# A change to a kernel

A Trainium2 kernel in raw Bass. Each change is traced through the code before it is run; then its result is given, and at the end why.

## The inputs

From the reference program:

~~~python
kernel_name = 'mk_seq_preln_d1_jaxref_r4_368b89'
~~~

The reference program's inputs, by name, type and shape:

~~~text
L0_attn_hidden_states: float32 [16, 1024, 256]
L0_attn_in_proj_w: float32 [1024, 256]
L0_attn_conv_w: float32 [512, 4]
L0_attn_conv_b: float32 [512]
L0_attn_x_proj_w: float32 [96, 512]
L0_attn_dt_proj_w: float32 [512, 64]
L0_attn_dt_proj_b: float32 [512]
L0_attn_A_log: float32 [512, 16]
L0_attn_D: float32 [512]
L0_attn_out_proj_w: float32 [256, 512]
L0_ffn_ln1_weight: float32 [256]
L0_ffn_ln1_bias: float32 [256]
L0_ffn_ln2_weight: float32 [256]
L0_ffn_ln2_bias: float32 [256]
L0_ffn_qkv_weight: float32 [512, 256]
L0_ffn_proj_weight: float32 [256, 256]
L0_ffn_router_weight: float32 [256, 8]
L0_ffn_moe_w1: float32 [8, 256, 1024]
L0_ffn_moe_w2: float32 [8, 1024, 256]
~~~

## The kernel

This version passes the check below. Parts that the changes do not touch are left out, as marked.

~~~python
from contextlib import ExitStack
import concourse.bass as bass
from concourse import mybir
F32 = mybir.dt.float32
BF16 = mybir.dt.bfloat16
I32 = mybir.dt.int32
ALU = mybir.AluOpType
ACT = mybir.ActivationFunctionType
AXX = mybir.AxisListType.X
P = 128
S, L, H = 16, 1024, 256
TOKENS = S * L
DI, NS, R, TAPS = 512, 16, 64, 4
CH = DI // P
KH = H // P
T = 512
TB = T // P
HALVES = L // T
EPS = 1e-5
# ... lines 20 to 26 stand in the diff
    def sb(self, name, shape, dtype=F32):
        return self.ctx.enter_context(self.nc.sbuf_tensor(self.prefix + name, shape, dtype))
    def ps(self, name, shape, dtype=F32):
        return self.ctx.enter_context(self.nc.psum_tensor(self.prefix + name, shape, dtype))
    def sem(self, name):
        return self.ctx.enter_context(self.nc.semaphore(self.prefix + name))
def count(block, per_block, done):
    b, half = block
    return b * (HALVES * per_block) + (half * per_block + done)
def wait(eng, sem, value):
    if isinstance(value, int) and value <= 0:
        return
    eng.wait_ge(sem, value)
def wait_apart(eng, sem, value, passed):
    if isinstance(value, int) and value <= 0:
# ... lines 42 to 48 stand in the diff
    POSITIONS = UNITS * PC
    RING = 4
    POOL_UNITS = [u for u in range(UNITS) if u % 5 in (1, 3)]
# ... lines 52 to 61 stand in the diff
            REST, REST, ("dt", 0, 1), ("out", 0, 4), ("dt", 1, 1), ("out", 1, 4), ("dt", 2, 1), REST, ("dt", 3, 1),
            REST, REST, ("z", 0, KH), ("z", 1, KH), ("z", 2, KH), ("z", 3, KH), REST, REST, REST, REST]
# ... lines 64 to 72 left out
    for kind, i, n in SIDE:
# ... lines 74 to 96 left out
    with ExitStack() as ctx:
        al = Allocator(nc, ctx, "m_")
        sb, sem = al.sb, al.sem
# ... lines 100 to 108 left out
        ident = sb("ident", [P, P])
# ... lines 110 to 135 left out
        h = sb("h", [P, RING, PC, T])
# ... lines 137 to 150 stand in the diff
        act_passed = sem("act_passed")
        x_loaded = sem("x_loaded")
# ... lines 153 to 179 left out
        summed = sem("summed")
# ... lines 181 to 188 stand in the diff
        def after(q):
            return (q[0], q[1] + 1) if q[1] < HALVES - 1 else (q[0] + 1, 0)
# ... lines 191 to 206 left out
        def _(sp):
            def wait_then(sem_, value):
                wait_apart(sp, sem_, value, sp_passed)
            def load_x(q):
                if not first(q):
                    wait_then(ln_done, count(q, 1, 0))
                sp.dma_start(xin[:], x_blocks[q[0], q[1]]).then_inc(x_loaded, 16)
# ... lines 214 to 219 left out
            def store_rows(q):
                wait_then(prep_taken, count(q, PREPS, prep_done("dbl", 0)))
                sp.dma_start(rows_bc[q[1], 0], dbl[96:96 + NS, q[1]]).then_inc(rows_stored, 16)
                sp.dma_start(rows_bc[q[1], 1], dbl[R:R + NS, q[1]]).then_inc(rows_stored, 16)
            def load_b(q, u):
# ... lines 225 to 227 left out
                sp.dma_start(bb[:, u % RING], rows_bc[q[1], 0, u % NS].partition_broadcast(P)).then_inc(b_loaded[u % RING], 16)
            def load_c(q, k):
# ... lines 230 to 234 left out
                sp.dma_start(cb[:, k % 2], rows_bc[q[1], 1, POOL_UNITS[k] % NS].partition_broadcast(P)).then_inc(c_loaded[k % 2], 16)
            load_x((0, 0))
            for dst, src in ((w_in[:], w["in_T"].rearrange("(k p) e -> p k e", p=P)),
# ... lines 238 to 242 left out
                sp.dma_start(dst, src).then_inc(s_weights, 16)
            sp.wait_ge(s_const, 7)
            w_xT = w["x_T"].rearrange("(c p) e -> p c e", p=P)
# ... lines 246 to 252 stand in the diff
            def body(b, last):
                for half in range(HALVES):
                    q = (b, half)
                    ends = last and half == HALVES - 1
                    for u in range(UNITS):
                        if u + RING - 1 < UNITS or not ends:
                            load_b(*unit_at(q, u + RING - 1))
                        to, later = unit_at(q, u + 2)
                        if later in POOL_UNITS and not (ends and to is not q):
                            load_c(to, POOL_UNITS.index(later))
                        if first(q) and u + 1 in POOL_UNITS and u == 0:
                            load_c(q, 0)
                        if u == 0 and not last:
# ... lines 266 to 273 stand in the diff
                            store_result(before(q))
            sequences(sp, body)
            g = (S - 1, HALVES - 1)
# ... lines 277 to 287 stand in the diff
            nc.gpsimd.memset(ident[:], 0.0).then_inc(s_const, 1)
# ... lines 289 to 292 left out
            nc.gpsimd.affine_select(out=ident[:], in_=ident[:], compare_op=ALU.not_equal, fill=1.0,
                                    base=0, pattern=[[-1, P]], channel_multiplier=1).then_inc(s_const, 1)
            for part, row in enumerate((0, 32, 64)):
                pool.wait_ge(s_const, 8 + part)
                nc.gpsimd.affine_select(out=pick[:], in_=pick[:], compare_op=ALU.not_equal, fill=1.0,
                                        base=-row, pattern=[[-1, NS], [0, P]], channel_multiplier=1).then_inc(s_const, 1)
            def inverse_deviation(q):
                wait(pool, stats_done, count(q, 2, 2))
                wait(pool, ln_done, count(q, 1, 0))
                nc.gpsimd.tensor_tensor(rstd[:], moments[:, :, 1], eps[:], ALU.add).then_inc(rstd_done, 1)
                nc.gpsimd.tensor_tensor(shift[:], moments[:, :, 0], minus_one[:], ALU.mult).then_inc(rstd_done, 1)
# ... lines 304 to 306 left out
                nc.gpsimd.tensor_tensor(shift[:], shift[:], rstd[:], ALU.mult).then_inc(rstd_done, 1)
            def du_part(q, part):
                cs = slice(part * PC, (part + 1) * PC)
                wait(pool, delta_done, count(q, CH, (part + 1) * PC))
                nc.gpsimd.tensor_tensor(du[:, q[1], cs], delta[:, q[1], cs], xc[:, q[1], cs], ALU.mult).then_inc(du_done, 1)
# ... lines 312 to 335 left out
            def body(b, last):
                for half in range(HALVES):
                    q = (b, half)
                    ends = last and half == HALVES - 1
                    for u in range(UNITS):
                        if u in DU_AT and not ends:
                            du_part(after(q), DU_AT.index(u))
                        if u + 2 < UNITS or not ends:
                            make_dbu(*unit_at(q, u + 2))
                        to, earlier = unit_at(q, u - 1)
                        if earlier in POOL_UNITS and not (first(q) and u == 0):
                            weigh_state(to, earlier)
                        if u == STATS_AT // PC + 2 and not last:
                            inverse_deviation(after(after(q)))
# ... lines 350 to 456 left out
            def body(b, last):
                for half in range(HALVES):
                    scan_block((b, half), last and half == HALVES - 1, not last)
# ... lines 460 to 564 left out
            def body(b, last):
                for half in range(HALVES):
                    scan_block((b, half), last and half == HALVES - 1, not last)
# ... lines 568 to 576 left out
        def _(pe):
# ... lines 578 to 653 left out
            def sum_unit(q, u):
# ... lines 655 to 666 left out
                ins.then_inc(summed, 1)
# ... lines 668 to 684 left out
            def body(b, last):
                for half in range(HALVES):
                    scan_block((b, half), last and half == HALVES - 1)
# ... lines 688 to 691 left out
            for k, (kind, i) in enumerate(out_uses):
# ... lines 693 to 699 stand in the diff
    PAIR = HEADS // KV
    GROUPS = PLACES // GL
    SP2 = S // GROUPS
    ITEMS = BLOCKS * GROUPS
    COLS = GL * PAIR * S
    SEGS = COLS // S
    X_RING, RES_RING, SIDE_BANKS = 4, 3, 4
# ... lines 707 to 711 left out
    RESIDUAL, PROJ, STATS2, NORM2, ROUTER = 21, 22, 23, 24, 26
    STEPS = ITEMS + ROUTER
    def items(step, lag):
        k = step - lag
        return (k,) if 0 <= k < ITEMS else ()
    side_order = []
    for step in range(STEPS):
        for kind, lag in (("router", ROUTER), ("norm", FRONT), ("proj", PROJ), ("q", FRONT), ("kv", FRONT),
                          ("back", TURN_BACK), ("norm2", NORM2)):
            side_order += [(kind, k) for k in items(step, lag)]
    side_index = {use: n for n, use in enumerate(side_order)}
    with ExitStack() as ctx:
        al = Allocator(nc, ctx, "a_")
        sb, sem = al.sb, al.sem
# ... lines 726 to 729 left out
        ident = sb("ident", [P, P])
# ... lines 731 to 734 left out
        one = sb("one", [P, SP2])
# ... lines 736 to 747 left out
        xT = sb("xT", [P, 2, KH, SP2 * P])
# ... lines 749 to 768 left out
        n2_sb = sb("n2", [P, 2, SP2, H])
# ... lines 770 to 775 left out
        s_w = sem("weights")
        s_const = sem("const")
        cleared = sem("cleared")
        x_loaded = [sem("x_loaded%d" % r) for r in range(X_RING)]
# ... lines 780 to 804 left out
        n2_done = sem("n2_done")
# ... lines 806 to 813 stand in the diff
        def group(k):
# ... lines 815 to 819 left out
        def turns(k, ring, n=1):
            return 16 * n * (k // ring + 1)
        @block.sync
        def _(sp):
            def load_x(k):
                b, s = part(k)
                wait(sp, n1_done, k - X_RING + 1)
                sp.dma_start(xa[:, k % X_RING], x1_b[b][:, s]).then_inc(x_loaded[k % X_RING], 16)
            def place_keys(k):
# ... lines 829 to 831 left out
                for g in range(KV):
                    rows = slice(g * HD, (g + 1) * HD)
                    sp.dma_start(kx[rows, k % 2, g], kT[rows, b % 2, l]).then_inc(k_placed[k % 2], 16)
# ... lines 835 to 876 left out
        def _(pool):
# ... lines 878 to 914 left out
            def inverse_deviation_2(k):
                wait(pool, stats2_done, 2 * k + 2)
                wait(pool, n2_done, k - 1)
                nc.gpsimd.tensor_tensor(rs2[:, k % 2], moments2[:, k % 2, :, 1], eps[:], ALU.add).then_inc(rs2_done, 1)
                pool.wait_ge(rs2_done, MADE_BY_POOL_2 * k + 1)
                nc.gpsimd.tensor_tensor(rs2[:, k % 2], rs2[:, k % 2], minus_half[:], ALU.pow).then_inc(rs2_done, 1)
            def place_values(k):
                wait(pool, v_turned, k + 1)
                wait(pool, out_made, k - 1)
                for g in range(KV):
                    rows = slice(g * S, (g + 1) * S)
# ... lines 926 to 937 stand in the diff
            act.wait_ge(s_const, 8)
            def normalise(k):
                wait(act, rs_done, MADE_BY_POOL * (k + 1))
                wait(act, norm_made, k - 1)
                for s in range(SP2):
                    ins = nc.scalar.activation(n1[:, k % 2, s], xa[:, k % X_RING, s], ACT.Identity,
                                               scale=rr[:, k % 2, s:s + 1], bias=shift_n[:, k % 2, s:s + 1])
# ... lines 945 to 953 left out
            def take_q(k):
# ... lines 955 to 958 left out
                nc.scalar.activation(qT[:, b % 2, :, s], bank, ACT.Copy, scale=HD ** -0.5).then_inc(q_taken, 1)
# ... lines 960 to 1109 left out
        def _(pe):
# ... lines 1111 to 1193 left out
            for step in range(STEPS):
# ... lines 1195 to 1209 left out
                for k in items(step, TURN_BACK):
# ... lines 1211 to 1220 stand in the diff
        raw = sb("raw", [P, B, S, E])
        prob = sb("prob", [P, TILES, E])
        best = [sb("best0", [P, TILES, E]), sb("best1", [P, TILES, E])]
        work = sb("work", [P, TILES, E])
        rank = sb("rank", [P, TILES, E])
        chosen = sb("chosen", [P, TILES, E])
        top = sb("top", [P, TOPK, TILES])
# ... lines 1228 to 1267 stand in the diff
                nc.tensor.matmul(within[:, part].rearrange("p t e -> p (t e)"), earlier[:],
                                 chosen[:, part].rearrange("p t e -> p (t e)"), start=True, stop=True)
                ins = nc.tensor.matmul(total[:, part].rearrange("p t e -> p (t e)"), ones[:],
                                       chosen[:, part].rearrange("p t e -> p (t e)"), start=True, stop=True)
            ins.then_inc(counted, 1)
        @block.vector
        def _(dve):
            n = [0]
            def after_last(ins):
                n[0] += 1
                ins.then_inc(step, 1)
                dve.wait_ge(step, n[0])
            def per_token(x):
                return x.unsqueeze(2).to_broadcast([P, TILES, E])
# ... lines 1282 to 1292 stand in the diff
            after_last(tt(prob[:], prob[:], per_token(line[:]), ALU.mult))
            for k in range(TOPK):
                after_last(nc.vector.reduce_max(top[:, k], prob[:], axis=AXX))
# ... lines 1296 to 1299 left out
                if k == 0:
                    after_last(nc.vector.scalar_tensor_tensor(out=prob[:], in0=best[0][:], scalar=-2.0, in1=prob[:],
                                                              op0=ALU.mult, op1=ALU.add))
            after_last(tt(chosen[:], best[0][:], best[1][:], ALU.add))
            after_last(tt(line[:], top[:, 0], top[:, 1], ALU.add))
# ... lines 1305 to 1316 stand in the diff
            after_last(tt(rank[:], rank[:], per_expert(first_slot[:]), ALU.add))
            for k in range(TOPK):
                after_last(tt(prob[:], best[k][:], work[:], ALU.mult))
# ... lines 1320 to 1595 stand in the diff
    from concourse.bass_utils import run_bass_kernel_spmd as _run
# ... lines 1597 to 1600 left out
    arrays = {
# ... lines 1602 to 1609 left out
        "qkv_T": qkv.transpose(1, 0, 2, 3).reshape(4 * P, H).T,
        "proj_T": proj.transpose(1, 0, 2, 3).reshape(2 * P, H),
# ... lines 1612 to 1624 stand in the diff
~~~

## The check

Each version is built for the chip and then run in the instruction-level simulator with its race detector on. The run must end, and the outputs must be finite and agree with the reference within bounds. A version can fail by a data race, a semaphore race, a deadlock, NaN or inf, wrong values, a read of memory that it has not written, or a refusal by the build. The simulator fills memory that was never written with NaN and refuses most reads of bytes that still belong to an earlier tile. The race detector takes semaphore waits and drains, with what follows from them, as order. Queue order serves between TensorE's matmuls and transposes, except in the row-tile case below; on another engine it does not order a compute instruction's write after an earlier compute instruction's read, whatever the distance. It also counts as data races, when nothing orders them, two engines on one PSUM bank and 32-partition quadrant, reads included; two matmuls from different row tiles of one tiling mode into one bank and quadrant; and two Pool instructions in which different Q7 cores both read or both write the same 16 partitions, the cores being counted from each operand's start partition. A wait on an engine's compute instruction covers its earlier compute instructions. Most reads of SBUF or PSUM bytes last written under another tensor's name are refused, padding included.

## Change 1, to the kernel above

~~~diff
--- before.py
+++ after.py
@@ -20,7 +20,9 @@
 HEADS, KV, HD = 16, 8, 16
 EXPERTS, TOPK, FFN = 8, 2, 1024
 CAP = 5120
-SLOTS = EXPERTS * CAP
+SB = 256
+NB = (TOKENS * TOPK + EXPERTS * (SB - 1)) // SB
+COLS = NB * SB // P
 class Allocator:
     def __init__(self, nc, ctx, prefix):
         self.nc, self.ctx, self.prefix = nc, ctx, prefix
@@ -42,7 +44,7 @@
         return
     eng.wait_ge(sem, value)
     eng.sem_inc(passed, 1)
-def mamba_stage(nc, x, w, x1, rows_bc, slot_rows, slot_out):
+def mamba_stage(nc, x, w, x1, rows_bc):
     PASSES, SIDE_BANKS = 2, 3
     PC = CH // PASSES
     UNITS = PASSES * NS
@@ -52,10 +54,6 @@
     VECTOR_UNITS = [u for u in range(UNITS) if u not in POOL_UNITS]
     PU, VU = len(POOL_UNITS), len(VECTOR_UNITS)
     GATE_AT = 4
-    ZEROS = 1296
-    CLEARED_AT = (6, 16)
-    ROWS_CLEARED = len(CLEARED_AT) * S * HALVES * P * ZEROS // H
-    assert SLOTS <= ROWS_CLEARED <= slot_rows.shape[0]
     REST = (None, 0, 1)
     SIDE = [("xnT", 0, 1), ("xnT", 1, 1), REST, ("x", 0, KH), ("x", 1, KH), REST, ("conv", 0, TAPS), ("x", 2, KH),
             ("conv", 1, TAPS), ("x", 3, KH), ("conv", 2, TAPS), REST, ("conv", 3, TAPS), REST, REST, ("dbl", 0, CH),
@@ -137,14 +135,12 @@
         prod = sb("prod", [P, RING, PC, T])
         h_end = sb("h_end", [P, UNITS, PC])
         xres = sb("xres", [P, TB, H])
-        zeros = sb("zeros", [P, ZEROS])
         decay = al.ps("decay", [P, PC, T])
         c_bank = al.ps("c_bank", [P, T])
         y_bank = al.ps("y_bank", [P, PC, T])
         side_bank = al.ps("side", [P, SIDE_BANKS, T])
         s_weights = sem("weights")
         s_const = sem("const")
-        cleared, dump_cleared = sem("cleared"), sem("dump_cleared")
         s_a = sem("a")
         s_diag = sem("diag")
         dve_passed, sp_passed = sem("dve_passed"), sem("sp_passed")
@@ -181,8 +177,6 @@
         end_saved = sem("end_saved")
         x_blocks = x.rearrange("s (h j p) m -> s h p j m", h=HALVES, p=P)
         x1_blocks = x1.rearrange("s (h j p) m -> s h p j m", h=HALVES, p=P)
-        cleared_rows = slot_rows[0:ROWS_CLEARED, :].rearrange("r m -> (r m)").rearrange(
-            "(s h n p z) -> s h n p z", h=HALVES, n=len(CLEARED_AT), p=P, z=ZEROS)
         block = ctx.enter_context(nc.Block())
         def before(q):
             return (q[0], q[1] - 1) if q[1] else (q[0] - 1, HALVES - 1)
@@ -246,7 +240,6 @@
             for col, src in ((0, slice(0, R)), (R, slice(R + NS, R + 2 * NS)), (96, slice(R, R + NS))):
                 sp.dma_start(w_x[:, :, col:col + src.stop - src.start], w_xT[:, :, src]).then_inc(s_weights, 16)
             load_x((0, 1))
-            sp.dma_start(slot_out[SLOTS:SLOTS + P, :], zeros[:, 0:H]).then_inc(dump_cleared, 16)
             store_rows((0, 0))
             for u in range(RING - 1):
                 load_b((0, 0), u)
@@ -266,8 +259,6 @@
                             load_x(after(after(q)))
                         if u == 1 and not first(q):
                             load_residual(before(q))
-                        if u in CLEARED_AT:
-                            sp.dma_start(cleared_rows[q[0], half, CLEARED_AT.index(u)], zeros[:]).then_inc(cleared, 16)
                         if u == STORE_ROWS_AT and not ends:
                             store_rows(after(q))
                         if u == UNITS - 3 and not first(q):
@@ -277,11 +268,8 @@
             load_residual(g)
             store_result(g)
             sp.wait_ge(x1_stored, 16 * S * HALVES)
-            sp.wait_ge(cleared, 16 * len(CLEARED_AT) * S * HALVES)
-            sp.wait_ge(dump_cleared, 16)
         @block.gpsimd
         def _(pool):
-            nc.gpsimd.memset(zeros[:], 0.0)
             nc.gpsimd.memset(minus_half[:], -0.5).then_inc(s_const, 1)
             nc.gpsimd.memset(minus_one[:], -1.0).then_inc(s_const, 1)
             nc.gpsimd.memset(eps[:], EPS).then_inc(s_const, 1)
@@ -693,7 +681,7 @@
                 wait(pe, out_taken, count(before(q), OUTS, OUTS))
                 for piece in range(4):
                     fill(q, kind, i, piece, 4)
-def attention_stage(nc, x1, w, base, n2, logits):
+def attention_stage(nc, x1, w, out, n2, logits):
     PLACES = P
     BLOCKS = L // PLACES
     GL = 16
@@ -806,8 +794,8 @@
         norm2_made, norm2_taken = sem("norm2_made"), sem("norm2_taken")
         router_made, router_taken = sem("router_made"), sem("router_taken")
         x1_b = x1.rearrange("s (b p) m -> b p s m", p=P)
-        base_b = base.rearrange("s (b p) m -> b p s m", p=P)
-        n2_b = n2.rearrange("s (b p) m -> b p s m", p=P)
+        base_b = out[0:TOKENS].rearrange("(s b p) m -> b p s m", s=S, p=P)
+        n2_b = n2.rearrange("(s b p) m -> b p s m", s=S, p=P)
         block = ctx.enter_context(nc.Block())
         def part(k):
             return k // GROUPS, slice(k % GROUPS * SP2, (k % GROUPS + 1) * SP2)
@@ -926,12 +914,12 @@
                     nc.gpsimd.dma_start(vbd[rows, k % 2, g], vtr[rows, k % 2, g % 2]).then_inc(v_placed[k % 2], 16)
             pool.wait_ge(s_const, 8)
             for step in range(STEPS):
+                for k in items(step, STATS2):
+                    inverse_deviation_2(k)
                 for k in items(step, STATS):
                     inverse_deviation(k)
                 for k in items(step, VDIAG):
                     place_values(k)
-                for k in items(step, STATS2):
-                    inverse_deviation_2(k)
         @block.scalar
         def _(act):
             act.wait_ge(s_w, 16 * 4)
@@ -1211,10 +1199,12 @@
                     turn_back(k)
                 for k in items(step, NORM2):
                     turn_norm("norm2", k, n2_sb, n2_done, norm2_made)
-def routing_stage(nc, logits, slot_of, weight_of):
+def routing_stage(nc, logits, info, weight_row):
     TILES = TOKENS // P
     B = L // P
     E = EXPERTS
+    STEPS = CAP // SB
+    SCATTERS_OPEN = 16
     with ExitStack() as ctx:
         al = Allocator(nc, ctx, "r_")
         sb, sem = al.sb, al.sem
@@ -1228,40 +1218,80 @@
         line = sb("line", [P, TILES])
         kept = sb("kept", [P, TOPK, TILES])
         slot_f = sb("slot_f", [P, TOPK, TILES])
+        place = sb("place", [P, TOPK, TILES])
+        slot_of = sb("slot_of", [P, TOPK, TILES], I32)
+        entry = sb("entry", [P, TOPK, TILES, 2])
+        token_i = sb("token_i", [P, TILES], I32)
+        empty_i = sb("empty_i", [P, 1], I32)
+        empty = sb("empty", [P, COLS, 2])
         desc = sb("desc", [P, E])
-        first_slot = sb("first_slot", [P, E])
         ones = sb("ones", [P, P])
         earlier = sb("earlier", [P, P])
+        block_i = sb("block_i", [P, NB], I32)
+        step_i = sb("step_i", [P, STEPS], I32)
+        row_i = sb("row_i", [P, 1], I32)
+        block_f = sb("block_f", [P, NB])
+        step_f = sb("step_f", [P, STEPS])
+        row_f = sb("row_f", [P, 1])
+        counts = sb("counts", [P, E])
+        over = sb("over", [P, E, STEPS])
+        blocks_of = sb("blocks_of", [P, E])
+        blocks_to = sb("blocks_to", [P, E])
+        first_slot = sb("first_slot", [P, E])
+        passed_e = sb("passed_e", [P, NB, E])
+        expert_f = sb("expert_f", [P, NB])
         within = al.ps("within", [P, TILES, E])
         total = al.ps("total", [P, TILES, E])
         loaded = sem("loaded")
         const = sem("const")
+        emptied = sem("emptied")
         step = sem("step")
         exped = sem("exped")
         counted = sem("counted")
-        CONST = 3 + 2 * E
-        STEP_CHOSEN = 19
+        listed = sem("listed")
+        scattered = [sem("scattered0"), sem("scattered1")]
+        CONST = 8 + E
+        STEP_EMPTY, STEP_CHOSEN = 3, 27
         block = ctx.enter_context(nc.Block())
         @block.sync
         def _(sp):
-            sp.dma_start(raw[:], logits.rearrange("b p s e -> p b s e")).then_inc(loaded, 16)
+            sp.dma_start(raw[:], logits.rearrange("b p s e -> b p (s e)").rearrange("b p z -> p b z")).then_inc(loaded, 16)
+            sp.wait_ge(step, STEP_EMPTY)
+            sp.dma_start(info.rearrange("(p c) z -> p (c z)", p=P), empty[:].rearrange("p c z -> p (c z)")).then_inc(emptied, 16)
         @block.gpsimd
         def _(pool):
+            nc.gpsimd.memset(empty[:], 0.0).then_inc(const, 1)
+            nc.gpsimd.iota(empty_i[:], pattern=[[0, 1]], base=TOKENS, channel_multiplier=1).then_inc(const, 1)
+            nc.gpsimd.iota(token_i[:], pattern=[[P, TILES]], base=0, channel_multiplier=1).then_inc(const, 1)
+            nc.gpsimd.iota(block_i[:], pattern=[[1, NB]], base=0, channel_multiplier=0).then_inc(const, 1)
+            nc.gpsimd.iota(step_i[:], pattern=[[SB, STEPS]], base=0, channel_multiplier=0).then_inc(const, 1)
+            nc.gpsimd.iota(row_i[:], pattern=[[0, 1]], base=0, channel_multiplier=1).then_inc(const, 1)
+            for e in range(E):
+                nc.gpsimd.memset(desc[:, e:e + 1], float(E - e)).then_inc(const, 1)
             nc.gpsimd.memset(ones[:], 1.0).then_inc(const, 1)
             nc.gpsimd.memset(earlier[:], 1.0).then_inc(const, 1)
-            for e in range(E):
-                nc.gpsimd.memset(desc[:, e:e + 1], float(E - e)).then_inc(const, 1)
-                nc.gpsimd.memset(first_slot[:, e:e + 1], float(e * CAP)).then_inc(const, 1)
-            pool.wait_ge(const, 2)
+            pool.wait_ge(const, CONST)
             nc.gpsimd.affine_select(out=earlier[:], in_=earlier[:], compare_op=ALU.is_gt, fill=0.0,
                                     base=0, pattern=[[1, P]], channel_multiplier=-1).then_inc(const, 1)
+            pool.wait_ge(listed, 1)
+            pool.wait_ge(emptied, 16)
+            for n in range(TILES * TOPK):
+                tile, k = n // TOPK, n % TOPK
+                turn = n // SCATTERS_OPEN
+                if n % SCATTERS_OPEN == 0:
+                    wait(pool, scattered[turn % 2], 16 * SCATTERS_OPEN * (turn // 2))
+                nc.gpsimd.indirect_dma_start(
+                    info, bass.IndirectOffsetOnAxis(ap=slot_of[:, k, tile:tile + 1], axis=0),
+                    entry[:, k, tile], None, bounds_check=P * COLS - 1, oob_is_err=False).then_inc(scattered[turn % 2], 16)
+            for done in scattered:
+                pool.wait_ge(done, 16 * TILES * TOPK // 2)
         @block.scalar
         def _(act):
-            act.wait_ge(step, 3)
+            act.wait_ge(step, 11)
             nc.scalar.activation(prob[:], prob[:], ACT.Exp).then_inc(exped, 1)
         @block.tensor
         def _(pe):
-            pe.wait_ge(const, CONST)
+            pe.wait_ge(const, CONST + 1)
             pe.wait_ge(step, STEP_CHOSEN)
             for half in range(2):
                 part = slice(half * TILES // 2, (half + 1) * TILES // 2)
@@ -1282,11 +1312,21 @@
             def per_expert(x):
                 return x.unsqueeze(1).to_broadcast([P, TILES, E])
             tt = nc.vector.tensor_tensor
-            dve.wait_ge(const, CONST)
+            dve.wait_ge(const, CONST + 1)
+            after_last(nc.vector.tensor_copy(row_f[:], empty_i[:]))
+            after_last(nc.vector.tensor_scalar(empty[:, :, 0], empty[:, :, 0], row_f[:], None, ALU.add))
+            after_last(nc.vector.tensor_copy(row_f[:], row_i[:]))
+            assert n[0] == STEP_EMPTY
+            for k in range(TOPK):
+                after_last(nc.vector.tensor_copy(entry[:, k, :, 0], token_i[:]))
+            after_last(nc.vector.tensor_copy(block_f[:], block_i[:]))
+            after_last(nc.vector.tensor_copy(step_f[:], step_i[:]))
+            after_last(nc.vector.memset(kept[:], 0.0))
             dve.wait_ge(loaded, 16)
             after_last(nc.vector.tensor_copy(prob[:].rearrange("p (s b) e -> p b s e", b=B), raw[:]))
             after_last(nc.vector.reduce_max(line[:], prob[:], axis=AXX))
             after_last(tt(prob[:], prob[:], per_token(line[:]), ALU.subtract))
+            assert n[0] == 11
             dve.wait_ge(exped, 1)
             after_last(nc.vector.reduce_sum(line[:], prob[:], axis=AXX))
             after_last(nc.vector.reciprocal(line[:], line[:]))
@@ -1305,12 +1345,19 @@
             assert n[0] == STEP_CHOSEN, n
             after_last(nc.vector.reciprocal(line[:], line[:]))
             for k in range(TOPK):
-                after_last(tt(top[:, k], top[:, k], line[:], ALU.mult))
+                after_last(tt(entry[:, k, :, 1], top[:, k], line[:], ALU.mult))
             dve.wait_ge(counted, 1)
             for e in range(E):
                 ins = nc.vector.tensor_tensor_scan(rank[:, :, e], ones[:, 0:TILES], total[:, :, e], 0.0,
                                                    ALU.mult, ALU.add)
             after_last(ins)
+            after_last(nc.vector.tensor_scalar(counts[:], rank[:, TILES - 1], float(CAP), None, ALU.min))
+            after_last(tt(over[:], counts[:].unsqueeze(2).to_broadcast([P, E, STEPS]),
+                          step_f[:].unsqueeze(1).to_broadcast([P, E, STEPS]), ALU.is_gt))
+            after_last(nc.vector.reduce_sum(blocks_of[:], over[:], axis=AXX))
+            after_last(nc.vector.tensor_tensor_scan(blocks_to[:], ones[:, 0:E], blocks_of[:], 0.0, ALU.mult, ALU.add))
+            after_last(tt(first_slot[:], blocks_to[:], blocks_of[:], ALU.subtract))
+            after_last(nc.vector.tensor_scalar(first_slot[:], first_slot[:], float(SB), None, ALU.mult))
             after_last(tt(rank[:], rank[:], total[:], ALU.subtract))
             after_last(tt(rank[:], rank[:], within[:], ALU.add))
             after_last(nc.vector.tensor_scalar(work[:], rank[:], float(CAP), None, ALU.is_lt))
@@ -1320,276 +1367,177 @@
                 after_last(nc.vector.reduce_sum(kept[:, k], prob[:], axis=AXX))
                 after_last(tt(prob[:], best[k][:], rank[:], ALU.mult))
                 after_last(nc.vector.reduce_sum(slot_f[:, k], prob[:], axis=AXX))
-            after_last(tt(weight_of[:], top[:], kept[:], ALU.mult))
-            after_last(nc.vector.scalar_tensor_tensor(out=slot_f[:], in0=slot_f[:], scalar=float(-SLOTS), in1=kept[:],
+            after_last(nc.vector.tensor_copy(slot_of[:], slot_f[:]))
+            after_last(nc.vector.tensor_scalar(slot_of[:], slot_of[:], P - 1, None, ALU.bitwise_and))
+            after_last(nc.vector.tensor_scalar(place[:], slot_of[:], COLS - 1.0 / P, None, ALU.mult))
+            after_last(nc.vector.scalar_tensor_tensor(out=slot_f[:], in0=slot_f[:], scalar=1.0 / P, in1=place[:],
+                                                      op0=ALU.mult, op1=ALU.add))
+            after_last(nc.vector.scalar_tensor_tensor(out=slot_f[:], in0=slot_f[:], scalar=float(-P * COLS), in1=kept[:],
                                                       op0=ALU.add, op1=ALU.mult))
-            after_last(nc.vector.tensor_scalar(slot_f[:], slot_f[:], float(SLOTS), None, ALU.add))
-            after_last(nc.vector.tensor_copy(slot_of[:], slot_f[:]))
-def in_pairs(eng, body):
-    body(0)
-    with eng.Fori(1, S // 2 - 1) as pair:
-        body(pair)
-    body(S // 2 - 1)
-def dispatch_stage(nc, n2, slot_of, slot_rows):
-    B = L // P
-    with ExitStack() as ctx:
-        al = Allocator(nc, ctx, "d_")
-        rows = al.sb("rows", [P, 2, B, H])
-        index = al.sb("index", [P, 2, TOPK, B], I32)
-        loaded = [al.sem("loaded0"), al.sem("loaded1")]
-        scattered = [al.sem("scattered0"), al.sem("scattered1")]
-        indexed = al.sem("indexed")
-        passed, passed_pool = al.sem("passed"), al.sem("passed_pool")
-        PER_S = 16 * TOPK * B
-        block = ctx.enter_context(nc.Block())
-        @block.sync
-        def _(sp):
-            def body(pair):
-                for half in range(2):
-                    wait_apart(sp, scattered[half], pair * PER_S, passed)
-                    sp.dma_start(rows[:, half], n2.rearrange("s (b p) m -> s p b m", p=P)[2 * pair + half]).then_inc(loaded[half], 16)
-            in_pairs(sp, body)
-        @block.vector
-        def _(dve):
-            def body(pair):
-                for half in range(2):
-                    wait(dve, scattered[half], pair * PER_S)
-                    col = pair * (2 * B) + half * B
-                    nc.vector.tensor_copy(index[:, half], slot_of[:, :, bass.ds(col, B)]).then_inc(indexed, 1)
-            in_pairs(dve, body)
-        @block.gpsimd
-        def _(pool):
-            def body(pair):
-                for half in range(2):
-                    wait(pool, loaded[half], pair * 16 + 16)
-                    wait_apart(pool, indexed, pair * 2 + (half + 1), passed_pool)
-                    for b in range(B):
-                        for k in range(TOPK):
-                            nc.gpsimd.indirect_dma_start(
-                                slot_rows, bass.IndirectOffsetOnAxis(ap=index[:, half, k, b:b + 1], axis=0),
-                                rows[:, half, b], None, bounds_check=SLOTS - 1, oob_is_err=False).then_inc(scattered[half], 16)
-            in_pairs(pool, body)
-            for half in range(2):
-                pool.wait_ge(scattered[half], S // 2 * PER_S)
-def expert_stage(nc, w, slot_rows, slot_out):
-    SB = 512
-    BLOCKS = CAP // SB
+            after_last(nc.vector.tensor_scalar(slot_f[:], slot_f[:], float(P * COLS), None, ALU.add))
+            nc.vector.tensor_copy(slot_of[:], slot_f[:]).then_inc(listed, 1)
+            after_last(tt(passed_e[:], blocks_to[:].unsqueeze(1).to_broadcast([P, NB, E]),
+                          block_f[:].unsqueeze(2).to_broadcast([P, NB, E]), ALU.is_le))
+            after_last(nc.vector.reduce_sum(expert_f[:], passed_e[:], axis=AXX))
+            after_last(nc.vector.tensor_scalar(expert_f[:], expert_f[:], float(E - 1), float(P), ALU.min, ALU.mult))
+            after_last(nc.vector.tensor_scalar(expert_f[:], expert_f[:], row_f[:], None, ALU.add))
+            after_last(nc.vector.tensor_copy(weight_row[:], expert_f[:]))
+def expert_stage(nc, w, n2, info, weight_row, out):
     FC = FFN // P
-    Y_START, T_START = 2 + 2 * BLOCKS, 4
+    J = SB // P
+    W_RING, X_RING, Y_RING, T_RING, U_RING = 3, 3, 3, 2, 4
+    PER_U = 512 // SB
+    UG = FC // PER_U
     with ExitStack() as ctx:
         al = Allocator(nc, ctx, "e_")
         sb, sem = al.sb, al.sem
-        w1 = sb("w1", [P, 2, KH, FFN])
-        w2 = sb("w2", [P, 2, FC, H])
+        w1 = sb("w1", [P, W_RING, KH, FFN])
+        w2 = sb("w2", [P, W_RING, FC, H])
         ln2 = sb("ln2", [P, 4, KH])
         ident = sb("ident", [P, P])
-        xe = sb("xe", [P, 2, 4, H])
+        listing = sb("listing", [P, COLS, 2])
+        token = sb("token", [P, COLS], I32)
+        xe = sb("xe", [P, X_RING, J, H])
         xT = sb("xT", [P, 2, KH, SB])
         a = sb("a", [P, 2, FC, SB])
-        ye = sb("ye", [P, 2, 4, H])
-        tbank = al.ps("tbank", [P, 2, SB])
-        ubank = al.ps("ubank", [P, 2, SB])
-        ybank = al.ps("ybank", [P, 2, 4, H])
-        ln_loaded = sem("ln_loaded")
-        w_loaded = [sem("w_loaded0"), sem("w_loaded1")]
-        x_loaded = [sem("x_loaded0"), sem("x_loaded1")]
+        ye = sb("ye", [P, Y_RING, J, H])
+        tbank = al.ps("tbank", [P, T_RING, KH, SB])
+        ubank = al.ps("ubank", [P, U_RING, PER_U, SB])
+        ybank = al.ps("ybank", [P, 2, J, H])
+        ln_loaded, listed = sem("ln_loaded"), sem("listed")
+        token_made = sem("token_made")
         const = sem("const")
-        t_made, t_free = sem("t_made"), sem("t_free")
+        w_loaded = [sem("w_loaded%d" % r) for r in range(W_RING)]
+        x_loaded = [sem("x_loaded%d" % r) for r in range(X_RING)]
+        t_made, t_taken = sem("t_made"), sem("t_taken")
         u_made, u_taken = sem("u_made"), sem("u_taken")
-        y_made, y_free = sem("y_made"), sem("y_free")
-        y_stored, ye_free = sem("y_stored"), sem("ye_free")
-        sp_passed = sem("sp_passed")
-        pool_passed, pe_passed = sem("pool_passed"), sem("pe_passed")
-        x_b = slot_rows.rearrange("(n j p) m -> n p j m", j=4, p=P)
-        y_b = slot_out[0:SLOTS, :].rearrange("(n j p) m -> n p j m", j=4, p=P)
-        w1_e = w["w1"].rearrange("e (k p) f -> e p k f", p=P)
-        w2_e = w["w2"].rearrange("e (c p) m -> e p c m", p=P)
+        y_made, y_taken = sem("y_made"), sem("y_taken")
+        added = sem("added")
         block = ctx.enter_context(nc.Block())
-        def each_block(eng, body, expert=None):
-            with eng.Fori(0, EXPERTS // 2) as pair:
-                for half in range(2):
-                    if expert:
-                        expert(pair, half)
-                    with eng.Fori(0, BLOCKS // 2) as two:
-                        for sub in range(2):
-                            body(pair * BLOCKS + two + half * (BLOCKS // 2), half, sub)
+        def turns(n, ring, each):
+            return 16 * each * (n // ring + 1)
         @block.sync
         def _(sp):
+            sp.dma_start(listing[:].rearrange("p c z -> p (c z)"),
+                         info.rearrange("(p c) z -> p (c z)", p=P)).then_inc(listed, 16)
             sp.dma_start(ln2[:], w["ln_vecs"]).then_inc(ln_loaded, 16)
-            sp.dma_start(xe[:, 0], x_b[0]).then_inc(x_loaded[0], 16)
-            def weights(pair, half):
-                e = pair * 2 + half
-                wait_apart(sp, y_free, e * BLOCKS + (Y_START - BLOCKS), sp_passed)
-                sp.dma_start(w1[:, half], w1_e[e]).then_inc(w_loaded[half], 16)
-                sp.dma_start(w2[:, half], w2_e[e]).then_inc(w_loaded[half], 16)
-            def body(m, half, sub):
-                n = m * 2 + sub
-                wait_apart(sp, t_free, n * 2 + T_START, sp_passed)
-                sp.dma_start(xe[:, 1 - sub], x_b[n + 1]).then_inc(x_loaded[1 - sub], 16)
-            each_block(sp, body, weights)
         @block.gpsimd
         def _(pool):
+            def load_weights(n):
+                wait(pool, y_made, n - W_RING + 1)
+                r = n % W_RING
+                for dst, src in ((w1, w["w1"]), (w2, w["w2"])):
+                    nc.gpsimd.indirect_dma_start(
+                        dst[:, r].rearrange("p k f -> p (k f)"), None, src,
+                        bass.IndirectOffsetOnAxis(ap=weight_row[:, n:n + 1], axis=0)).then_inc(w_loaded[r], 16)
+            def gather_rows(n):
+                wait(pool, t_made, n - X_RING + 1)
+                for j in range(J):
+                    col = n * J + j
+                    nc.gpsimd.indirect_dma_start(
+                        xe[:, n % X_RING, j], None, n2, bass.IndirectOffsetOnAxis(ap=token[:, col:col + 1], axis=0),
+                        bounds_check=TOKENS - 1, oob_is_err=False).then_inc(x_loaded[n % X_RING], 16)
+            def add_rows(n):
+                wait(pool, y_taken, n + 1)
+                wait(pool, added, 16 * J * n)
+                for j in range(J):
+                    col = n * J + j
+                    nc.gpsimd.indirect_dma_start(
+                        out, bass.IndirectOffsetOnAxis(ap=token[:, col:col + 1], axis=0),
+                        ye[:, n % Y_RING, j], None, compute_op=ALU.add).then_inc(added, 16)
+            load_weights(0)
+            nc.gpsimd.memset(xe[:], 0.0).then_inc(const, 1)
             nc.gpsimd.memset(ident[:], 0.0).then_inc(const, 1)
-            pool.wait_ge(const, 1)
+            pool.wait_ge(const, 2)
             nc.gpsimd.affine_select(out=ident[:], in_=ident[:], compare_op=ALU.not_equal, fill=1.0,
                                     base=0, pattern=[[-1, P]], channel_multiplier=1).then_inc(const, 1)
-            pool.sem_inc(ye_free, 2)
-            def body(m, half, sub):
-                n = m * 2 + sub
-                wait_apart(pool, y_free, n + (Y_START + 1), pool_passed)
-                nc.gpsimd.dma_start(y_b[n], ye[:, sub]).then_inc(y_stored, 16)
-                wait(pool, y_stored, n * 16 + 16)
-                pool.sem_inc(ye_free, 1)
-            each_block(pool, body)
+            pool.wait_ge(token_made, 1)
+            gather_rows(0)
+            load_weights(1)
+            gather_rows(1)
+            for n in range(NB):
+                if n + 2 < NB:
+                    gather_rows(n + 2)
+                    load_weights(n + 2)
+                if n >= 1:
+                    add_rows(n - 1)
+            add_rows(NB - 1)
+            pool.wait_ge(added, 16 * J * NB)
         @block.scalar
         def _(act):
             act.wait_ge(ln_loaded, 16)
-            act.sem_inc(t_free, T_START)
-            act.sem_inc(u_taken, 2)
-            def take_rows(n, sub):
+            def take_rows(n):
+                wait(act, t_made, n + 1)
                 for k in range(KH):
-                    wait(act, t_made, n * 2 + (k + 1))
-                    nc.scalar.activation(xT[:, sub, k], tbank[:, k], ACT.Identity, scale=ln2[:, 2, k:k + 1],
-                                         bias=ln2[:, 3, k:k + 1]).then_inc(t_free, 1)
-            take_rows(0, 0)
-            def body(m, half, sub):
-                n = m * 2 + sub
-                for c in range(FC):
-                    wait(act, u_made, n * FC + (c + 1))
-                    nc.scalar.activation(a[:, sub, c], ubank[:, c % 2], ACT.Gelu).then_inc(u_taken, 1)
-                take_rows(n + 1, 1 - sub)
-            each_block(act, body)
+                    ins = nc.scalar.activation(xT[:, n % 2, k], tbank[:, n % T_RING, k], ACT.Identity, scale=ln2[:, 2, k:k + 1],
+                                               bias=ln2[:, 3, k:k + 1])
+                ins.then_inc(t_taken, 1)
+            take_rows(0)
+            for n in range(NB):
+                wait(act, y_made, n - 1)
+                for g in range(UG):
+                    wait(act, u_made, n * UG + g + 1)
+                    nc.scalar.activation(a[:, n % 2, g * PER_U:(g + 1) * PER_U], ubank[:, (n * UG + g) % U_RING],
+                                         ACT.Gelu).then_inc(u_taken, 1)
+                if n + 1 < NB:
+                    take_rows(n + 1)
         @block.vector
         def _(dve):
-            dve.sem_inc(y_free, Y_START)
-            def body(m, half, sub):
-                n = m * 2 + sub
+            dve.wait_ge(listed, 16)
+            nc.vector.tensor_copy(token[:], listing[:, :, 0]).then_inc(token_made, 1)
+            for n in range(NB):
                 wait(dve, y_made, n + 1)
-                wait(dve, ye_free, n + 1)
-                nc.vector.tensor_copy(ye[:, sub], ybank[:, sub]).then_inc(y_free, 1)
-            each_block(dve, body)
+                wait(dve, added, 16 * J * (n - Y_RING + 1))
+                for j in range(J):
+                    col = n * J + j
+                    ins = nc.vector.tensor_scalar(ye[:, n % Y_RING, j], ybank[:, n % 2, j], listing[:, col, 1:2], None, ALU.mult)
+                ins.then_inc(y_taken, 1)
         @block.tensor
         def _(pe):
-            pe.wait_ge(const, 2)
-            def turn_rows(n, turn, sub):
-                wait(pe, x_loaded[sub], turn * 16 + 16)
+            pe.wait_ge(const, 3)
+            def turn_rows(n):
+                wait(pe, x_loaded[n % X_RING], turns(n, X_RING, J))
+                wait(pe, t_taken, n - T_RING + 1)
                 for k in range(KH):
-                    wait(pe, t_free, n * 2 + (k + T_START - 1))
-                    for j in range(4):
-                        ins = nc.tensor.transpose(tbank[:, k, j * P:(j + 1) * P], xe[:, sub, j, k * P:(k + 1) * P], ident[:])
-                    ins.then_inc(t_made, 1)
-            turn_rows(0, 0, 0)
-            def weights(pair, half):
-                wait_apart(pe, w_loaded[half], pair * 32 + 32, pe_passed)
-            def body(m, half, sub):
-                n = m * 2 + sub
-                wait(pe, t_free, n * 2 + (T_START + 2))
-                for c in range(FC):
-                    wait(pe, u_taken, n * FC + (c + 1))
-                    for k in range(KH):
-                        ins = nc.tensor.matmul(ubank[:, c % 2], w1[:, half, k, c * P:(c + 1) * P], xT[:, sub, k],
-                                               start=(k == 0), stop=(k == KH - 1))
+                    for j in range(J):
+                        ins = nc.tensor.transpose(tbank[:, n % T_RING, k, j * P:(j + 1) * P],
+                                                  xe[:, n % X_RING, j, k * P:(k + 1) * P], ident[:])
+                ins.then_inc(t_made, 1)
+            turn_rows(0)
+            for n in range(NB):
+                r = n % W_RING
+                wait(pe, w_loaded[r], turns(n, W_RING, 2))
+                wait(pe, t_taken, n + 1)
+                for g in range(UG):
+                    wait(pe, u_taken, n * UG + g - U_RING + 1)
+                    for i in range(PER_U):
+                        c = g * PER_U + i
+                        for k in range(KH):
+                            ins = nc.tensor.matmul(ubank[:, (n * UG + g) % U_RING, i], w1[:, r, k, c * P:(c + 1) * P],
+                                                   xT[:, n % 2, k], start=(k == 0), stop=(k == KH - 1))
                     ins.then_inc(u_made, 1)
-                turn_rows(n + 1, m + sub, 1 - sub)
-                wait(pe, u_taken, n * FC + (FC + 2))
-                wait(pe, y_free, n + (Y_START - 1))
-                for j in range(4):
+                if n + 1 < NB:
+                    turn_rows(n + 1)
+                wait(pe, u_taken, (n + 1) * UG)
+                wait(pe, y_taken, n - 1)
+                for j in range(J):
                     for c in range(FC):
-                        ins = nc.tensor.matmul(ybank[:, sub, j], a[:, sub, c, j * P:(j + 1) * P], w2[:, half, c],
+                        ins = nc.tensor.matmul(ybank[:, n % 2, j], a[:, n % 2, c, j * P:(j + 1) * P], w2[:, r, c],
                                                start=(c == 0), stop=(c == FC - 1))
                 ins.then_inc(y_made, 1)
-            each_block(pe, body, weights)
-def combine_stage(nc, base, slot_out, slot_of, weight_of, out):
-    B = L // P
-    with ExitStack() as ctx:
-        al = Allocator(nc, ctx, "c_")
-        rows = al.sb("rows", [P, 2, B, H])
-        got = al.sb("got", [P, 2, TOPK, B, H])
-        index = al.sb("index", [P, 2, TOPK, B], I32)
-        weight = al.sb("weight", [P, 2, TOPK, B])
-        loaded = [al.sem("loaded0"), al.sem("loaded1")]
-        gathered = [al.sem("gathered0"), al.sem("gathered1")]
-        stored = [al.sem("stored0"), al.sem("stored1")]
-        indexed, first_added, summed = al.sem("indexed"), al.sem("first_added"), al.sem("summed")
-        sp_passed, pool_passed, act_passed = al.sem("sp_passed"), al.sem("pool_passed"), al.sem("act_passed")
-        PER_S = 16 * TOPK * B
-        base_s = base.rearrange("s (b p) m -> s p b m", p=P)
-        out_s = out.rearrange("s (b p) m -> s p b m", p=P)
-        block = ctx.enter_context(nc.Block())
-        @block.sync
-        def _(sp):
-            def body(pair):
-                for half in range(2):
-                    wait_apart(sp, stored[half], pair * 16, sp_passed)
-                    sp.dma_start(rows[:, half], base_s[2 * pair + half]).then_inc(loaded[half], 16)
-            in_pairs(sp, body)
-        @block.scalar
-        def _(act):
-            def body(pair):
-                for half in range(2):
-                    wait_apart(act, summed, pair * 2 + (half + 1), act_passed)
-                    nc.scalar.dma_start(out_s[2 * pair + half], rows[:, half]).then_inc(stored[half], 16)
-            in_pairs(act, body)
-            for half in range(2):
-                act.wait_ge(stored[half], 16 * S // 2)
-        @block.gpsimd
-        def _(pool):
-            def body(pair):
-                for half in range(2):
-                    wait(pool, summed, pair * 2 + (half - 1))
-                    wait_apart(pool, indexed, pair * 4 + 2 * (half + 1), pool_passed)
-                    for b in range(B):
-                        for k in range(TOPK):
-                            nc.gpsimd.indirect_dma_start(
-                                got[:, half, k, b], None, slot_out,
-                                bass.IndirectOffsetOnAxis(ap=index[:, half, k, b:b + 1], axis=0)).then_inc(gathered[half], 16)
-            in_pairs(pool, body)
-        @block.vector
-        def _(dve):
-            def take_index(pair, half):
-                wait(dve, gathered[half], pair * PER_S)
-                wait(dve, summed, pair * 2 + (half - 1))
-                col = pair * (2 * B) + half * B
-                nc.vector.tensor_copy(index[:, half], slot_of[:, :, bass.ds(col, B)]).then_inc(indexed, 1)
-                nc.vector.tensor_copy(weight[:, half], weight_of[:, :, bass.ds(col, B)]).then_inc(indexed, 1)
-            def body(pair, ahead):
-                for half in range(2):
-                    wait(dve, loaded[half], pair * 16 + 16)
-                    wait(dve, gathered[half], pair * PER_S + PER_S)
-                    wait(dve, indexed, pair * 4 + 2 * (half + 1))
-                    for k in range(TOPK):
-                        if k:
-                            wait(dve, first_added, pair * 2 + (half + 1))
-                        for b in range(B):
-                            ins = nc.vector.scalar_tensor_tensor(
-                                out=rows[:, half, b], in0=got[:, half, k, b], scalar=weight[:, half, k, b:b + 1],
-                                in1=rows[:, half, b], op0=ALU.mult, op1=ALU.add)
-                        ins.then_inc(summed if k else first_added, 1)
-                    if ahead:
-                        take_index(pair + 1, half)
-            for half in range(2):
-                take_index(0, half)
-            with dve.Fori(0, S // 2 - 1) as pair:
-                body(pair, True)
-            body(S // 2 - 1, False)
 def build(nc, t, out):
     def scratch(name, shape):
         return nc.dram_tensor(name, shape, F32, kind="Internal").ap()
     x1 = scratch("x1", (S, L, H))
-    base = scratch("base", (S, L, H))
-    n2 = scratch("n2", (S, L, H))
+    n2 = scratch("n2", (TOKENS, H))
     logits = scratch("logits", (L // P, P, S, EXPERTS))
-    slot_rows = scratch("slot_rows", (SLOTS + 512, H))
-    slot_out = scratch("slot_out", (SLOTS + P, H))
+    info = scratch("info", (P * COLS, 2))
     rows_bc = scratch("rows_bc", (HALVES, 2, NS, T))
-    mamba_stage(nc, t["x"], t, x1, rows_bc, slot_rows, slot_out)
-    attention_stage(nc, x1, t, base, n2, logits)
-    with nc.sbuf_tensor("slot_of", [P, TOPK, TOKENS // P], I32) as slot_of, \
-            nc.sbuf_tensor("weight_of", [P, TOPK, TOKENS // P], F32) as weight_of:
-        routing_stage(nc, logits, slot_of, weight_of)
-        dispatch_stage(nc, n2, slot_of, slot_rows)
-        expert_stage(nc, t, slot_rows, slot_out)
-        combine_stage(nc, base, slot_out, slot_of, weight_of, out)
+    mamba_stage(nc, t["x"], t, x1, rows_bc)
+    attention_stage(nc, x1, t, out, n2, logits)
+    with nc.sbuf_tensor("weight_row", [P, NB], I32) as weight_row:
+        routing_stage(nc, logits, info, weight_row)
+        expert_stage(nc, t, n2, info, weight_row, out)
 def kernel(**inputs):
     import numpy as _np
     import concourse.bacc as _bacc
@@ -1612,13 +1560,13 @@
         "router": g[f + "router_weight"],
         "ln_vecs": _np.stack([g[f + n] for n in ("ln1_weight", "ln1_bias", "ln2_weight", "ln2_bias")]
                              ).reshape(4, KH, P).transpose(2, 0, 1),
-        "w1": g[f + "moe_w1"],
-        "w2": g[f + "moe_w2"],
+        "w1": g[f + "moe_w1"].reshape(EXPERTS, KH, P, FFN).transpose(0, 2, 1, 3).reshape(EXPERTS * P, KH * FFN),
+        "w2": g[f + "moe_w2"].reshape(EXPERTS, FFN // P, P, H).transpose(0, 2, 1, 3).reshape(EXPERTS * P, FFN // P * H),
     }
     arrays = {k: _np.ascontiguousarray(a) for k, a in arrays.items()}
     nc = _bacc.Bacc("TRN2", target_bir_lowering=False, num_devices=1)
     t = {k: nc.dram_tensor("in_" + k, a.shape, F32, kind="ExternalInput").ap() for k, a in arrays.items()}
-    out = nc.dram_tensor("out", (S, L, H), F32, kind="ExternalOutput").ap()
+    out = nc.dram_tensor("out", (TOKENS + P, H), F32, kind="ExternalOutput").ap()
     build(nc, t, out)
     r = _run(nc, [{"in_" + k: a for k, a in arrays.items()}], core_ids=[0])
-    return r.results[0]["out"]
+    return r.results[0]["out"][:TOKENS].reshape(S, L, H)
~~~

### Trace

1. The hunks, in order.
- Constants: `SLOTS` goes. `NB = (32768 + 8*255)//256 = 135`, `COLS = 135*256//128 = 270`.
- `mamba_stage`: `zeros`, `cleared`, `dump_cleared`, their DMAs and final waits are removed.
- `attention_stage`: `base_b` now views `out[0:TOKENS]`, `n2_b` views the flat `n2`. On Pool, `inverse_deviation_2` moves to the front of each step.
- `routing_stage`: new tiles, the DRAM table `info`, semaphores `emptied`, `listed`, `scattered[2]`, `CONST = 16`, new step counts, a new `raw` load, 256 scatters.
- `dispatch_stage` and `combine_stage` are removed. `expert_stage` is rewritten with rings, gathers and accumulating scatters into `out`.
- `build` and `kernel`: `out` becomes `(TOKENS + P, H)`, weights are reshaped to `(E*P, 2048)`.

2. Mamba removals. The waits that go are `cleared` and `dump_cleared`, and only the removed DMAs raised them. The `zeros` memset raised no semaphore, so the `s_const` counts stay. Closed.

3. Pool reorder. Can `inverse_deviation_2(k)` now block something it needs? It waits on `stats2_done >= 2k+2` and `n2_done >= k-1`. `STATS`, `VDIAG` and the DVE order are left out. By the printed lags, item k = step − 23 reached `PROJ` at lag 22 and `n2_done` comes at lag 24 for an earlier item. A cycle would need the DVE work that it waits for to wait in turn, directly or through another engine, on `inverse_deviation` or `place_values` of the same step. Those lines are not printed.

4. The `raw` load. The source is now `b p (s e)` then `p b z`, shape [128, 8, 128]. The destination stays `raw[:]`, shape [128, 8, 16, 8]. The element counts and order agree, but the rank differs, 3 against 4. The Trainium skill does not say whether a DMA accepts this, so the question stays open.

5. Routing counts. Pool raises `const` six times, then 8 for `desc`, then 2: 16 = `CONST`. `affine_select` waits for 16 and makes 17, which PE and DVE wait for. DVE steps: 3 at the first assert, two `entry` copies (5), `block_f`, `step_f`, `kept` (8), copy, max, subtract (11). The old ACT wait of 3 and old `STEP_CHOSEN` of 19 both move by 8, to 11 and 27. The counts agree.

6. `empty`. Step 2 writes column 0 as 16384 + p, column 1 stays 0. SP waits for `step >= 3`, then stores to `info`. Step 3 rewrites `row_f` after `after_last` of step 2. The scatters wait on `emptied >= 16`, which orders them after that store.

7. Slot arithmetic. `counts` is the last scanned `rank`, capped at 5120. `blocks_of` counts steps 0, 256, … below the count, the ceiling of count/256. Total blocks are at most 135, so slots stay below 34560 = `P*COLS`. With s = 128c + p: `place = p*(270 − 1/128)`, plus s/128, gives 270p + c. The largest p*(34559/128) has numerator under 2^24, so it is exact in fp32. Dropped entries become 34560, above `bounds_check = 34559`. `bitwise_and` runs I32 to I32 with an integer immediate, and is followed by `after_last`.

8. Neighbours of the `listed` instruction. `tensor_copy(slot_of[:], slot_f[:]).then_inc(listed, 1)` has no own wait, but the next instruction reads `blocks_to`, `block_f` and writes `passed_e` only. Its earlier reader of `slot_of` is covered by `after_last`. `expert_f` counts experts whose `blocks_to <= n`, the owner of block n, capped at 7, then ×128 + p. This matches the rows of the reshaped weights.

9. Scatter semaphores. Each turn is 16 DMAs, 256 counts. Turn 2 waits `scattered[0] >= 256`, the full total of turn 0, before issuing more on it. Turn 15 waits `scattered[1] >= 1792`. The end waits 2048 each. No partial count is waited on.

10. Do the scatters race on `info`? Turn 0 issues 16 indirect DMAs with destination `info` and no wait between them. Their actual rows are distinct slots, since rank is unique per expert. A detector that takes the whole destination pattern would object. The removed dispatch issued 16 unordered scatters into `slot_rows` and the passing version was not flagged, which shows the detector goes by the rows reached. The distinct rows close it, with dropped entries skipped.

11. Expert space. PSUM: `tbank` 2×2×256×4 = 2 banks, `ubank` 4 banks, `ybank` 2 banks, 8 in all, one bank per ring slot. SBUF per partition: 24 + 24 + 6 + 4 + 16 + 6 KiB plus about 4 KiB, far below the limit.

12. PE and ACT rings. Within a `ubank` slot the groups i = 0, 1 run in sequence, so the second `start` clears bits only of a finished group. `turn_rows(2)` waits `t_taken >= 1`, the reader of slot 0. Group index 4 waits `u_taken >= 1`. `take_rows(n+1)` overwrites `xT` read by block n−1 matmuls, covered by `t_made >= n+2`, a later PE instruction. `a[:, n%2]` waits `y_made >= n−1`. `ybank` waits `y_taken >= n−1`. Each closes on its wait.

13. Loads. `gather_rows(3)` waits `t_made >= 1`, which follows `x_loaded[0] >= 32`, and `load_weights(3)` waits `y_made >= 1`. Totals 32 per turn match `turns`. Empty slots index 16384 + p, above `bounds_check = 16383`, so `xe` keeps the memset zeros or older rows. The memset is covered by `const >= 2` on Pool and `const >= 3` on PE.

14. Deadlock? Pool at trip n waits `y_made >= n` (block n−1), then `y_taken >= n`. DVE block n−1 needs `added >= 32(n−3)`, from `add_rows(n−4)`, issued earlier. No cycle forms.

15. The `added` waits. Pool waits `32n` before `add_rows(n)`, the full total so far. DVE at block n waits `32(n−2)`. Can that wait be unordered with later increments? `add_rows(n−2)` needs only `y_taken >= n−1`, so it can issue before DVE reaches this wait. But it issues only after Pool saw exactly 32(n−2), so the value always passes through that full total. The wait is met by one set of increments.

16. Two accumulating DMAs in one `add_rows`. j = 0 and j = 1 run with no wait between them. Real tokens in one block are distinct, since a token picks an expert once. Empty slots both index row 16384 + p. If partition p is empty in both columns, both DMAs read-modify-write `out[16384+p]`. The Trainium skill, DMA: Bandwidth & Descriptors, says an accumulating DMA beside another access of the same bytes is unordered and loses writes. Padding totals at least 34560 − 32768 = 1792 slots over 8 expert tails and the trailing blocks. Avoiding overlap allows at most 128 empties per block with a tail, 1024 in all, so some block has both columns empty at some p on every input.

17. Who writes `out[TOKENS:]`? Attention writes only `out[0:TOKENS]`. No line clears the dump rows, and `add_rows` has no `bounds_check` to skip them. The first block with any empty slot makes the accumulate read never-written rows. That is expert 0's tail block, unless its count is a multiple of 256. The read of j = 1 or j = 0 there precedes or accompanies the overlap of step 16. Whether the simulator refuses this DRAM read or only yields NaN in rows that are sliced off is not shown.

18. Weighing. The rank mismatch of step 4 could stop the build but is unproven. The unwritten read of step 17 is certain and comes first, but may only leave NaN in `out`, trimmed by `[:TOKENS]`. The write overlap of step 16 is certain on every input and squarely the detector's concern. The forecast is a data race on the dump rows of `out`, with the unwritten read as the nearest alternative.

Verdict before the run: it fails with a data race (chance of passing: 10 in 100).

### Result

The version failed with a data race.

~~~text
RaceCondition: Single-core race (core 0)
READ(out) without proper synchronization with prior op WRITE(out) that updates e_added to 720, but this READ only waited on e_added >= 704. Both are SDMA packets (numbered per (queue, engine) ring, over the whole run, in the order their producers registered them): prior is packet #916 on SWDGE queue 0 (qPoolDynamic) engine 14; current is packet #917 on SWDGE queue 0 (qPoolDynamic) engine 14: same ring (engine 14), but no packet from #916 up to (not including) #917 carries DMB, and a bit on the later packet itself orders nothing before it. Remedy: DMB on the earlier packet (or one between them) [cut]
Prior Instruction I-24789 :  PL DMACopy out=[dt.float32@out_set:[[256, 16512], [1, 256]]] in=[dt.float32@e_ye_set+512:[[1536, 128], [1, 256]], dt.int32@e_token_set+44:[[270, 128], [1, 1]], R[Pool_last_index_24787]] queue=qPoolDynamic mode=Copy oob_is_err=True cce_op=AluOpType.add single_packet=False ant_dge_precooked=False  update:S[e_added]+=16
Current Instruction I-24792 :  PL DMACopy out=[dt.float32@out_set:[[256, 16512], [1, 256]]] in=[dt.float32@e_ye_set+768:[[1536, 128], [1, 256]], dt.int32@e_token_set+45:[[270, 128], [1, 1]], R[Pool_last_index_24790]] queue=qPoolDynamic mode=Copy oob_is_err=True cce_op=AluOpType.add single_packet=False ant_dge_precooked=False  update:S[e_added]+=16
~~~

## Trying a fix

Step 16 found this. Token columns 44 and 45 are j = 0 and 1 of `add_rows(22)`: Pool waited for 704 = 32*22, and I-24789 raises `e_added` to 720 unawaited. Real tokens differ, so the padding must be skipped; a wait would still accumulate onto step 17's unwritten rows.

~~~diff
--- before.py
+++ after.py
@@ -1445,5 +1445,6 @@
                     nc.gpsimd.indirect_dma_start(
                         out, bass.IndirectOffsetOnAxis(ap=token[:, col:col + 1], axis=0),
-                        ye[:, n % Y_RING, j], None, compute_op=ALU.add).then_inc(added, 16)
+                        ye[:, n % Y_RING, j], None, bounds_check=TOKENS - 1, oob_is_err=False,
+                        compute_op=ALU.add).then_inc(added, 16)
             load_weights(0)
             nc.gpsimd.memset(xe[:], 0.0).then_inc(const, 1)
@@ -1567,5 +1568,5 @@
     nc = _bacc.Bacc("TRN2", target_bir_lowering=False, num_devices=1)
     t = {k: nc.dram_tensor("in_" + k, a.shape, F32, kind="ExternalInput").ap() for k, a in arrays.items()}
-    out = nc.dram_tensor("out", (TOKENS + P, H), F32, kind="ExternalOutput").ap()
+    out = nc.dram_tensor("out", (TOKENS, H), F32, kind="ExternalOutput").ap()
     build(nc, t, out)
     r = _run(nc, [{"in_" + k: a for k, a in arrays.items()}], core_ids=[0])
~~~

Empty slots name 16384 + p, above 16383, so neither accumulate touches them; the remaining rows of a block are distinct, and blocks stay ordered by `added`. With the dump rows gone, every row of `out` is written by attention. The risk is that an accumulating scatter handles skipping, or a fully skipped transfer, unlike the gather that already uses the same bound. The accumulates of blocks after 22 were also never reached. A pass is likelier than a failure. Chance of passing: 77 in 100.

The patched version passed the check.

The run confirms that the bounded accumulate passes, fully skipped transfers included: an expert's slots fill in order, so a block with an empty slot in its first column has a wholly empty second column. The patched version was not run on a chip. It cures the fault, adds no wait and gives up only the dump rows. "the padding must be skipped" is too strong: distinct rows for the two columns would also end the overlap. That attention writes every row of `out` rests on left-out lines. The trimmed tensor was not tested alone.

## Why change 1 failed

The rule is in the message and in the Trainium skill, DMA: Bandwidth & Descriptors: one queue does not order a DMA's read of bytes after an earlier DMA's write of them, and an accumulate reads its destination before it writes it. Here both columns of block 22 named the dump row 16384 + p for some partition p.

Before the change the expert stage stored each block with a plain DMA to its own rows of `slot_out`, so padding had rows of its own.

On a chip an addition could be lost (not run), but only in rows that `[:TOKENS]` discards.

The trace in hindsight. Step 16 decided it by the real cause, and its counts hold: at least 1792 empty slots, at most 1024 without overlap.

The result settles step 4: the build took the `raw` load. The unwritten read of step 17 was not what the failing run reported, and the patched version no longer makes it. Step 10 leaned on the earlier passing dispatch; its inference that the detector goes by rows reached fits a first report at block 22, not block 0. Step 3 rested on left-out lines; the runs passed that stage without deadlock.

To carry over. List the rows that each accumulating DMA issued between two waits on the completion semaphore can name, padding and dump rows included. Two such DMAs that can touch the same row, with no wait or explicit drain between them, are unordered, even on one queue.
